# A change to a kernel

A Trainium2 kernel in raw Bass. Each change is traced through the code before it is run; then its result is given, and at the end why.

## The inputs

From the reference program:

~~~python
kernel_name = 'mk_xattn_ffn_d2_seqx_r8_6f5bc6'
~~~

The reference program's inputs, by name, type and shape:

~~~text
x: float32 [4, 256, 256]
ctx_2048: float32 [4, 512, 256]
mask_BxS2_ik0: int32 [4, 512]
L0_xattn_Wq: float32 [256, 256]
L0_xattn_bq: float32 [256]
L0_xattn_Wk: float32 [256, 256]
L0_xattn_bk: float32 [256]
L0_xattn_Wv: float32 [256, 256]
L0_xattn_bv: float32 [256]
L0_xattn_Wo: float32 [256, 256]
L0_xattn_bo: float32 [256]
L0_xattn_ln_gamma: float32 [256]
L0_xattn_ln_beta: float32 [256]
L0_xattn_residual_scale: float32 []
L0_ffn_w_router: float32 [8, 256]
L0_ffn_wg: float32 [8, 640, 256]
L0_ffn_wu: float32 [8, 640, 256]
L0_ffn_wd: float32 [8, 256, 640]
L0_ffn_sg: float32 [2, 640, 256]
L0_ffn_su: float32 [2, 640, 256]
L0_ffn_sd: float32 [2, 256, 640]
L1_xattn_Wq: float32 [256, 256]
L1_xattn_bq: float32 [256]
L1_xattn_Wkv: float32 [256, 512]
L1_xattn_bkv: float32 [512]
L1_xattn_Wp: float32 [256, 256]
L1_xattn_bp: float32 [256]
L1_ffn_Wr: float32 [256, 8]
L1_ffn_Wg: float32 [8, 256, 176]
L1_ffn_Wu: float32 [8, 256, 176]
L1_ffn_Wd: float32 [8, 176, 256]
L1_ffn_Sg: float32 [256, 704]
L1_ffn_Su: float32 [256, 704]
L1_ffn_Sd: float32 [704, 256]
L1_ffn_Wsg: float32 [256, 1]
~~~

## The kernel

This version passes the check below. Parts that the changes do not touch are left out, as marked.

~~~python
import math
from contextlib import ExitStack
import concourse.bass as bass
from concourse import mybir
F32 = mybir.dt.float32
F32R = mybir.dt.float32r
BF16 = mybir.dt.bfloat16
F16 = mybir.dt.float16
I32 = mybir.dt.int32
ALU = mybir.AluOpType
ACT = mybir.ActivationFunctionType
AX = mybir.AxisListType
P = 128
BATCH, SEQ, KEYS, D = 4, 256, 512, 256
H, HD = 16, 16
NT = BATCH * SEQ // P
NK = BATCH * KEYS // P
KT = KEYS // P
QT = SEQ // P
C = D // P
ROW = 32
# ... lines 22 to 25 left out
NE = 8
# ... lines 27 to 34 left out
        self.ring, self.ahead, self.before, self.after = ring, ahead, before, after
        self.reach, self.last = ring // steps, NE + before + after - 1
FFN0 = FeedForward("f0", width=128, steps=5, ring=5, ahead=2, before=1, after=1)
FFN1 = FeedForward("f1", width=128, steps=2, ring=6, ahead=3, before=2, after=1)
WEIGHTS = {}
# ... lines 40 to 45 left out
CUT = WEIGHTS["kv1"][0]
ROWS = {n: i * D for i, n in enumerate(("bv0", "bo0", "gamma", "beta", "bq1", "bk1", "bv1", "bp1"))}
def warm_up(pe, bank, lhs, rhs, matmuls=10):
    for _ in range(matmuls):
        pe.matmul(bank, lhs, rhs, start=True, stop=True)
# ... lines 51 to 54 left out
        self.eng, self.sh = eng, sh
# ... lines 56 to 62 left out
def setup_block(nc, sh, dram, sem):
    with ExitStack() as ctx:
# ... lines 65 to 76 left out
        with nc.Block() as block:
# ... lines 78 to 88 left out
            def _(act):
                act.dma_start(mask_i[:, :], dram["mask"]).then_inc(small_in, 16)
                act.dma_start(sh.rows[:, :], dram["rows"].to_broadcast([P, len(ROWS) * D])).then_inc(small_in, 16)
# ... lines 92 to 146 left out
def transpose_split_pe(pe, sh, turn, source, banks):
    for n in range(2 * C):
        half, c = n // C, n % C
        pe.wait_ge(sh.xn_ready, NT * turn + 4 * half + 4)
# ... lines 151 to 154 left out
def transpose_split_act(act, sh, turn, banks):
    for n in range(2 * C):
        half, c = n // C, n % C
        act.wait_ge(sh.turned, 2 * C * turn + n + 1)
        act.activation(sh.xt_hi[:, c, half * 512:(half + 1) * 512], banks[n][:, :], ACT.Copy).then_inc(sh.hi_ready, 1)
def transpose_split_dve(dve, sh, turn, banks):
    for n in range(2 * C):
        half, c = n // C, n % C
        cols = slice(half * 512, (half + 1) * 512)
        dve.wait_ge(sh.hi_ready, 2 * C * turn + n + 1)
# ... lines 165 to 167 left out
    last = None
# ... lines 169 to 174 left out
def weight(sh, name, c, lo=0, hi=None):
    at, cols = WEIGHTS[name]
    layer, at = (1, at - CUT) if at >= CUT else (0, at)
# ... lines 178 to 180 left out
def norm_dve(dve, step, sh, turn, source, stats, aggr, rstd):
# ... lines 182 to 184 left out
    dve.wait_ge(sh.std_ready, turn + 1)
    step(dve.reciprocal(rstd[:, :], rstd[:, :]))
def norm_act(act, sh, turn, rstd):
    act.wait_ge(sh.std_asked, turn + 1)
    act.activation(rstd[:, :], rstd[:, :], ACT.Sqrt).then_inc(sh.std_ready, 1)
def norm_block(nc, sh, sem, tag, router, experts, dram):
    with ExitStack() as ctx:
        def sb(name, shape, dt=F32):
            return ctx.enter_context(nc.sbuf_tensor(f"{name}_{tag}", shape, dt))
# ... lines 194 to 198 left out
        turn = 2 if router == "r0" else 5
# ... lines 200 to 208 left out
        sums = [sb(f"sums{i}", [P, 2 * NE]) for i in range(4)]
# ... lines 210 to 214 left out
        with nc.Block() as block:
# ... lines 216 to 222 left out
            def _(pe):
                transpose_split_pe(pe, sh, turn, xn, banks)
                pe.wait_ge(sh.hi_ready, 2 * C * (turn + 1))
                pe.wait_ge(sh.lo_ready, 2 * C * (turn + 1))
# ... lines 227 to 239 left out
            def _(act):
# ... lines 241 to 245 left out
                if router == "r1":
                    act.activation(gate[:, :], gate[:, :], ACT.Exp, scale=-1.0).then_inc(answered, 1)
# ... lines 248 to 322 left out
def attention0_block(nc, sh, dram, sem):
    W = QT * P
# ... lines 325 to 329 left out
    with ExitStack() as ctx:
        def sb(name, shape, dt=F32):
            return ctx.enter_context(nc.sbuf_tensor(name, shape, dt))
# ... lines 333 to 342 left out
        proj = [ctx.enter_context(nc.psum_tensor(f"proj{i}", [P, 512], F32)) for i in range(2)]
        score = [ctx.enter_context(nc.psum_tensor(f"score0_{i}", [P, 4, W], F32)) for i in range(2)]
# ... lines 345 to 349 left out
        score_done, clip_done, exp_done, pv_done = sem("score_done"), sem("clip_done"), sem("exp_done"), sem("pv_done")
        zeroed, probs_set, init, outs_done, recip_done = sem("zeroed0"), sem("probs_set"), sem("init0"), sem("outs_done"), sem("recip_done")
        v_done, v_free, turn_done, turn_free = sem("v_done"), sem("v_free"), sem("turn_done0"), sem("turn_free")
        with nc.Block() as block:
            @block.sync
            def _(sp):
                sp.dma_start(ctx_raw[:, :, :], dram["ctx"][0]).then_inc(ctx_in, 16)
                def to_slots(n, half, turn):
                    if turn is not None:
                        sp.wait_ge(slots_in[half], 16 * COPIES * turn)
                    for k, (name, parts) in enumerate((("flat_q", flat_q), ("flat_k", flat_k))):
                        sp.wait_ge(proj_lo, 2 * n + k + 1)
                        for part in range(2):
                            sp.dma_start(flat_parts[name][half, part], parts[part][:, :].bitcast(F32)).then_inc(flat_out[k], 16)
# ... lines 364 to 366 left out
                    for slot in range(SLOTS):
                        for i in range(2):
                            rows = slice(slot * ROW + i * HD, slot * ROW + (i + 1) * HD)
# ... lines 370 to 372 left out
                    for slot in range(SLOTS):
                        rows = slice(slot * ROW, (slot + 1) * ROW)
                        sp.dma_start(keys[half][rows, :, :].bitcast(F32), flat_parts["flat_k"][half, slot % 2].rearrange(
                            "(k r) n -> r k n", r=ROW)).then_inc(slots_in[half], 16)
# ... lines 377 to 391 left out
            def _(pool):
# ... lines 393 to 397 left out
                with pool.Fori(0, BATCH) as b:
                    pool.wait_ge(clip_done, 4 * QUADS * b + 2)
                    pool.sem_inc(clip_turn, 1)
                    pool.tensor_copy(exp_max_now[:, :], sh.exp_max[:, bass.ds(b * KT, KT), 0]).then_inc(max_set, 1)
                    pool.wait_ge(max_set, b + 1)
                    for g in range(QUADS):
                        group = QUADS * b + g
                        for i in range(KT):
                            pool.wait_ge(exp_done, 4 * group + i + 3)
# ... lines 407 to 411 left out
            def _(pe):
                def fill(name, half, tokens):
                    if name == "q0":
                        bank, rhs = proj[0][:, 0:W], lambda c: (sh.xt_hi[:, c, tokens], sh.xt_lo[:, c, tokens])
                    else:
                        bank, rhs = proj[1][:, :], lambda c: (ctx_hi[:, c, :], ctx_lo[:, c, :])
                    three_pass(pe, bank, lambda c: weight(sh, name, c, half * P, (half + 1) * P), rhs,
                               start=True, stop=True).then_inc(proj_done, 1)
                def fill_values(half):
                    for kt in range(KT):
                        rows = slice(kt * P, (kt + 1) * P)
# ... lines 423 to 427 left out
                def scores(quad, i):
                    half, at = quad // 2, quad % 2 * 4
# ... lines 430 to 433 left out
                def weigh(group, quad, i):
                    pe.wait_ge(clip_done, 4 * group + i + 3)
                    for h in range(4):
                        last = pe.matmul(out[quad % 2][h * ROW:(h + 1) * ROW, 0:W],
                                         values[quad // 2][:, i, quad % 2 * 4 + h, :],
                                         probs[i][:, h, :], start=i == 0, stop=i == KT - 1, skip_group_check=True)
                    last.then_inc(pv_done, 1)
# ... lines 441 to 459 left out
                with pe.Fori(0, BATCH) as b:
                    for g in range(QUADS):
                        group, n = QUADS * b + g, 2 * b + g // 2 + 2
                        batch = (b + 1) % BATCH
                        for i in range(3):
                            pe.wait_ge(exp_done, 4 * group + i + 2)
# ... lines 466 to 483 left out
                        pe.wait_ge(exp_done, 4 * group + 5)
# ... lines 485 to 497 left out
            def _(act):
# ... lines 499 to 505 left out
                def copy_outputs(group, par):
                    act.wait_ge(pv_done, 4 * group + 8)
                    act.wait_ge(turn_done, group + 2)
                    act.activation(outs[:, :], out[par][:, 0:W], ACT.Copy).then_inc(outs_done, 1)
                high(0, 0)
                high(1, 1)
                with act.Fori(0, BATCH) as b:
                    for g in range(QUADS):
                        group, par = QUADS * b + g, g % 2
                        for i in range(KT):
# ... lines 516 to 521 left out
                            act.activation(probs[i][:, :, :], score[i % 2][:, :, :], ACT.Exp,
                                           scale=HD ** -0.5).then_inc(exp_done, 1)
# ... lines 524 to 526 left out
            def _(dve):
# ... lines 528 to 533 left out
                def take_values(half, count):
                    dve.wait_ge(v_done, count)
                    at = ROWS["bv0"] + half * P
                    bias = sh.rows[:, at:at + P].rearrange("p (h d) -> p h d", h=H // 2)
                    dve.tensor_tensor(
                        values[half][:, :, :, 0:HD],
                        proj[0][:, :].rearrange("p (k h d) -> p k h d", k=KT, h=H // 2),
                        bias.unsqueeze(1).to_broadcast([P, KT, H // 2, HD]), ALU.add).then_inc(v_free, 1)
# ... lines 542 to 565 left out
                dve.sem_inc(exp_done, 2)
# ... lines 567 to 586 left out
def project_block(nc, sh, sem, tag, name):
    with ExitStack() as ctx:
        def sb(n, shape, dt=F32):
            return ctx.enter_context(nc.sbuf_tensor(f"{n}_{tag}", shape, dt))
# ... lines 591 to 593 left out
        outs = [ctx.enter_context(nc.psum_tensor(f"o_bank{n}_{tag}", [P, 512], F32)) for n in range(4)]
        turn = 1 if name == "o0" else 4
        out_done, beta_added = sem(f"out_done_{tag}"), sem(f"beta_added_{tag}")
        blank, blank_set, rows_blank = sb("blank", [P, 2 * D]), sem(f"blank_set_{tag}"), sem(f"rows_blank_{tag}")
        with nc.Block() as block:
# ... lines 599 to 607 left out
            def _(pe):
                transpose_split_pe(pe, sh, turn, sh.heads, banks)
                for t in range(NT):
                    if t % 4 == 0:
                        pe.wait_ge(sh.hi_ready, 2 * C * turn + C * (t // 4 + 1))
                        pe.wait_ge(sh.lo_ready, 2 * C * turn + C * (t // 4 + 1))
# ... lines 614 to 627 left out
            def _(dve):
# ... lines 629 to 635 left out
                def take(t):
                    dve.wait_ge(out_done, t // 2 + 1)
                    got = outs[t // 2][:, (t % 2) * D:(t % 2 + 1) * D]
# ... lines 639 to 658 left out
class Experts:
    def __init__(self, nc, ctx, sem, ffn):
        w, S, tag = ffn.width, ffn.ring, ffn.name
        def sb(n, shape, dt=F32):
            return ctx.enter_context(nc.sbuf_tensor(f"{n}_{tag}", shape, dt))
# ... lines 664 to 672 left out
        self.place = sb("place", [P, 2, NT], I32)
# ... lines 674 to 693 left out
def experts_block(nc, sh, dram, sem, own):
    ffn = own.ffn
    w, K, S, L, tag = ffn.width, ffn.steps, ffn.ring, ffn.ahead, ffn.name
    HALF = NT * P // 2
    TH = NT // 2
    G = 3
# ... lines 700 to 707 left out
    with ExitStack() as ctx:
        def sb(n, shape, dt=F32):
            return ctx.enter_context(nc.sbuf_tensor(f"{n}_{tag}", shape, dt))
# ... lines 711 to 739 left out
        def nth(step, it=0):
            return it * (GK // S) + (KA + step) // S
        with nc.Block() as block:
# ... lines 743 to 785 left out
            def _(pool):
# ... lines 787 to 793 left out
                for t in range(NT):
                    for i in range(2):
                        pool.indirect_dma_start(
                            back[i][:, t, :], None, all_out,
                            bass.IndirectOffsetOnAxis(ap=own.place[:, i, t:t + 1], axis=0)).then_inc(fetched[t // TH], 16)
# ... lines 799 to 801 left out
            def _(pe):
# ... lines 803 to 829 left out
                def rows_down(l, s):
                    bank, k = row_y[l // K % G], l % K
# ... lines 832 to 883 left out
            def _(act):
                def high(step, s, count, freed):
                    act.wait_ge(raw_in[s], count)
                    act.wait_ge(down_done, freed)
                    act.activation(hi[s][:, :], raw[s][:, :], ACT.Copy).then_inc(w_hi_done, 1)
                def rows_high(i, tile):
                    act.wait_ge(rows_turned, tile + 1)
                    act.activation(rows_hi[i % G][:, :, :].rearrange("p c n -> p (c n)"), turn_bank[:, :],
                                   ACT.Copy).then_inc(rows_hi_done, 1)
                def read_y(i, stored):
                    act.wait_ge(rows_stored[i % G], stored)
                    act.activation(rows_out[i % G][:, :, :].rearrange("p s d -> p (s d)"), row_y[i % G][:, :],
                                   ACT.Copy).then_inc(y_read, 1)
# ... lines 897 to 904 left out
                with act.Fori(0, TILES // G) as it:
                    for l in range(GK):
# ... lines 907 to 912 left out
                        act.activation(third(hid_hi, l), third(hid, l), ACT.Copy).then_inc(hi_done, 1)
# ... lines 914 to 930 left out
            def _(dve):
# ... lines 932 to 944 left out
                def hidden(u, tick, freed):
# ... lines 946 to 949 left out
                    if freed:
                        dve.wait_ge(down_done, freed)
# ... lines 952 to 955 left out
                def add(half, done):
                    dve.wait_ge(down_done, done)
                    for t in range(half * TH, (half + 1) * TH):
                        dve.scalar_tensor_tensor(
                            out=sh.x[:, t, :], in0=y[t // 2][:, (t % 2) * D:(t % 2 + 1) * D],
                            scalar=own.gate[:, t:t + 1], in1=sh.x[:, t, :], op0=ALU.mult,
                            op1=ALU.add).then_inc(added, 1)
                def mix(half, done):
                    tiles = range(half * TH, (half + 1) * TH)
                    dve.wait_ge(fetched[half], 32 * TH)
                    for i in range(2):
# ... lines 967 to 970 left out
                        dve.wait_ge(mixed, done + (i + 1) * len(tiles))
# ... lines 972 to 1006 left out
def keys1_block(nc, sh, dram, sem):
    with ExitStack() as ctx:
        def sb(n, shape, dt=F32):
            return ctx.enter_context(nc.sbuf_tensor(f"{n}_k1", shape, dt))
# ... lines 1011 to 1021 left out
        turn = [ctx.enter_context(nc.psum_tensor(f"turn{i}_k1", [P, 8 * P], BF16)) for i in range(2)]
# ... lines 1023 to 1031 left out
        STEPS = 14
        with nc.Block() as block:
# ... lines 1034 to 1039 left out
            def _(pool):
                pool.sem_inc(ctx_split, 1)
                with pool.Fori(0, BATCH + 1) as b:
                    pool.wait_ge(ctx_in, 16 * b + 16)
                    pool.wait_ge(kv_done, KT * b + 1)
# ... lines 1045 to 1054 left out
            def _(pe):
                pe.sem_inc(kv_done, 1)
                pe.sem_inc(turned, 1)
                def project(batch):
                    pe.wait_ge(ctx_split, batch + 2)
                    for kt in range(KT):
                        rows = slice(kt * P, (kt + 1) * P)
                        pe.wait_ge(kv_read, batch * KT + kt + 1)
# ... lines 1063 to 1067 left out
                with pe.Fori(0, BATCH) as b:
# ... lines 1069 to 1071 left out
                    for n in range(2 * TB):
                        pe.wait_ge(stacked, b * 2 * TB + n + 1)
                        for j in range(2 * KT):
                            hp, kt = 2 * (n % TB) + j // KT, j % KT
                            at = kt * H + 2 * hp
# ... lines 1077 to 1081 left out
            def _(act):
# ... lines 1083 to 1085 left out
                with act.Fori(0, BATCH) as b:
                    act.wait_ge(ints_ready, b + 1)
                    act.wait_ge(turned, b * 2 * TB + 1)
                    act.activation(stage_int[:, :, 0:3, :], scaled[:, :, :].unsqueeze(2).to_broadcast([P, KH, 3, HD]),
                                   ACT.Copy).then_inc(ints_staged, 1)
                    for n in range(2 * TB):
                        act.wait_ge(turned, b * 2 * TB + n + 2)
                        pair = 2 * (n % TB)
                        act.activation((sh.k_stack, sh.ki_stack)[n // TB][:, pair:pair + 2, bass.ds(b * KEYS, KEYS)],
                                       turn[n % 2][:, :].rearrange("p (h k) -> p h k", h=2),
                                       ACT.Copy).then_inc(stacked, 1)
            @block.vector
            def _(dve):
# ... lines 1099 to 1110 left out
                dve.sem_inc(kv_read, KT)
                with dve.Fori(0, BATCH) as b:
                    n = 0
                    def step(ins):
# ... lines 1115 to 1117 left out
                        dve.wait_ge(dve_step, b * STEPS + n)
                    for kt in range(KT):
                        dve.wait_ge(kv_done, b * KT + kt + 2)
                        dve.tensor_tensor(keys[:, kt * H:(kt + 1) * H, :].rearrange("p h d -> p (h d)"),
                                          kv[kt][:, 0:D], sh.rows[:, ROWS["bk1"]:ROWS["bk1"] + D], ALU.add)
                        dve.tensor_tensor(values[:, b * KT + kt, :], kv[kt][:, D:2 * D],
                                          sh.rows[:, ROWS["bv1"]:ROWS["bv1"] + D], ALU.add).then_inc(kv_read, 1)
                    dve.wait_ge(kv_read, KT + (b + 1) * KT)
                    dve.wait_ge(ints_staged, b + 1)
                    step(dve.tensor_reduce(scale[:, :], keys[:, :, :], AX.X, ALU.max, apply_absolute_value=True))
# ... lines 1128 to 1132 left out
                    dve.tensor_copy(sh.k_scale[:, bass.ds(b * KT, KT), :], scale[:, :].rearrange("p (k h) -> p k h", k=KT))
# ... lines 1134 to 1145 left out
                    assert n == STEPS
                    dve.sem_inc(stage_done, 1)
                vstep = Chain(dve, sh)
                dve.tensor_reduce(v_most[:, :], values[:, :, :].rearrange("p k j -> p j k"), AX.X, ALU.max,
# ... lines 1150 to 1157 left out
def queries1_block(nc, sh, sem):
    with ExitStack() as ctx:
        def sb(n, shape, dt=F32):
            return ctx.enter_context(nc.sbuf_tensor(f"{n}_q1", shape, dt))
        TH = NT * H
        queries = sh.heads[:, :, :].rearrange("p t (h d) -> p (t h) d", h=H)
        inverse = sb("inverse", [P, TH])
        stage = sb("stage", [P, TH, 4, HD], BF16)
        bank = [ctx.enter_context(nc.psum_tensor(f"q_bank{i}", [P, 512], F32)) for i in range(4)]
        turn = [ctx.enter_context(nc.psum_tensor(f"turn{i}_q1", [P, 8 * P], BF16)) for i in range(2)]
        q_done, staged, turned, stacked = sem("q_done"), sem("staged_q1"), sem("turned_q1"), sem("stacked_q1")
        with nc.Block() as block:
            @block.tensor
            def _(pe):
                for t in range(NT):
                    cols = slice(t * P, (t + 1) * P)
                    last = three_pass(pe, bank[t // 2][:, (t % 2) * D:(t % 2 + 1) * D],
# ... lines 1175 to 1178 left out
                for n in range(TH // 16):
# ... lines 1180 to 1182 left out
                    for j in range(8):
                        pair = 8 * n + j
                        last = pe.transpose(turn[n % 2][:, j * P:(j + 1) * P],
# ... lines 1186 to 1189 left out
            def _(act):
                for n in range(TH // 16):
                    act.wait_ge(turned, n + 1)
                    act.activation(sh.q_stack[:, 8 * n:8 * n + 8, :],
                                   turn[n % 2][:, :].rearrange("p (h k) -> p h k", h=8),
                                   ACT.Copy).then_inc(stacked, 1)
            @block.vector
            def _(dve):
                step = Chain(dve, sh)
                def take(t):
                    dve.wait_ge(q_done, t // 2 + 1)
                    return dve.scalar_tensor_tensor(
                        out=sh.heads[:, t, :], in0=bank[t // 2][:, (t % 2) * D:(t % 2 + 1) * D], scalar=HD ** -0.5,
                        in1=sh.bq1_scaled[:, :], op0=ALU.mult, op1=ALU.add)
                step.each((dve.memset(stage[:, :, 3, :], 0.0), dve.memset(sh.q_stage[:, :, 3, :], 0.0)))
                for half in range(2):
# ... lines 1206 to 1208 left out
                    step(dve.tensor_reduce(scale, queries[:, own, :], AX.X, ALU.max, apply_absolute_value=True))
# ... lines 1210 to 1213 left out
                    step.each(dve.tensor_scalar(stage[:, own, part, :], queries[:, own, :], MAGIC, -MAGIC,
                                                ALU.add, ALU.add) for part in range(3))
                    dve.sem_inc(staged, 1)
                    now, parts = queries[:, own, :], sh.q_stage[:, own, :, :]
                    step(dve.tensor_scalar(now, now, MAGIC, -MAGIC, ALU.add, ALU.add))
                    step(dve.tensor_tensor(now, now, scale.unsqueeze(2).to_broadcast([P, TH // 2, HD]), ALU.mult))
                    step(dve.tensor_copy(parts[:, :, 0, :], now))
                    step(dve.tensor_tensor(now, now, parts[:, :, 0, :], ALU.subtract))
                    step(dve.tensor_copy(parts[:, :, 1, :], now))
                    step(dve.tensor_tensor(parts[:, :, 2, :], now, parts[:, :, 1, :], ALU.subtract))
                step(dve.tensor_scalar(sh.q_scale_neg[:, :, 0], sh.q_scale[:, :, 0], -1.0, None, ALU.mult))
def attention1_block(nc, sh, sem):
    PAIRS, HALF = H // 2, NT // 2
    GROUPS = 2 * PAIRS
    CHUNKS = NK
    UNITS = HALF * NK * P // 512
# ... lines 1230 to 1242 stand in the diff
        v_sums = sb("v_sums", [P, 2, 2, H, HD], F16)
        v_pairs = exps[EXPS - 1][:, :, :].bitcast(F16).rearrange("p a (m i h d) -> p (a m) i h d", m=2, i=2, h=H)
# ... lines 1245 to 1325 stand in the diff
                def weigh(first):
                    group, c = first // CHUNKS, first % CHUNKS
                    pe.wait_ge(round_done, first + 2)
                    for shifted in (True, False) if c % 8 == 6 else (True,):
                        for i in range(2):
                            for h in range(2):
# ... lines 1332 to 1338 stand in the diff
                    last.then_inc(pv_done, 1)
                for n in range(UNITS):
                    look_scores(n, (1, 0))
                for n in range(UNITS, AHEAD):
                    if n == UNITS:
# ... lines 1344 to 1368 stand in the diff
                    p, half = pair_half(group)
                    rows = slice(half * HALF, (half + 1) * HALF)
                    stage = sh.q_stage[:, :, :, :].rearrange("p (t h) a d -> p t h a d", h=H)[
                        :, rows, 2 * p:2 * p + 2, 3, 0:9].rearrange("p t h (a b) -> p t h b a", b=3)
                    scale = sh.q_scale_neg[:, :, 0].rearrange("p (t h) -> p t h", h=H)[:, rows, 2 * p:2 * p + 2]
                    def over(tile):
                        return tile[:, :, :].unsqueeze(3).to_broadcast([P, HALF, 2, 3])
                    pool.wait_ge(top_done, group + 1)
                    pool.tensor_tensor(shift[:, :, :], top[:, :, :], scale, ALU.mult).then_inc(shift_set, 1)
                    pool.wait_ge(shift_set, 6 * group + 1)
                    pool.tensor_scalar(shift[:, :, :], shift[:, :, :], 1.0, LN255, ALU.mult, ALU.add).then_inc(shift_set, 1)
                    pool.wait_ge(shift_set, 6 * group + 2)
                    pool.tensor_copy(stage[:, :, :, 0, :], over(shift)).then_inc(shift_set, 1)
                    pool.wait_ge(shift_set, 6 * group + 3)
                    pool.tensor_tensor(rest[:, :, :], shift[:, :, :], stage[:, :, :, 0, 0], ALU.subtract).then_inc(shift_set, 1)
                    pool.wait_ge(shift_set, 6 * group + 4)
# ... lines 1385 to 1389 left out
                def scale_heads(group):
                    p, half = pair_half(group)
                    pool.wait_ge(heads_done, group + 1)
                    own = sh.heads[:, half * HALF:(half + 1) * HALF, p * 2 * HD:(p + 1) * 2 * HD]
                    pool.tensor_tensor(own, own, sh.v_scale[:, p * 2 * HD:(p + 1) * 2 * HD].unsqueeze(1).to_broadcast(
                        [P, HALF, 2 * HD]), ALU.mult).then_inc(scaled, 1)
                pool.memset(sum_col[:, :], 0.0).then_inc(init, 1)
                pool.tensor_tensor(fold[:, :], sh.ident[:, 0:2 * ROW], sh.ident[:, 2 * ROW:4 * ROW], ALU.add).then_inc(init, 1)
                pool.memset(back[:, :], -SHIFT).then_inc(init, 1)
                pool.wait_ge(init, 3)
                pool.memset(sum_col[:, HD:HD + 1], 1.0).then_inc(init, 1)
                v_four = sh.v_int[:, :, :, 0:HD].rearrange("p (m s i) h d -> p m s i h d", s=2, i=2)
                for i in range(2):
                    pool.tensor_tensor(v_pairs[:, :, i, :, :], v_four[:, :, 0, i, :, :], v_four[:, :, 1, i, :, :],
                                       ALU.subtract).then_inc(init, 1)
                pool.wait_ge(init, 6)
                v_two = v_pairs.rearrange("p (q m) i h d -> p q m i h d", m=2)
                for q in range(2):
                    pool.tensor_tensor(v_sums[:, q, :, :, :], v_two[:, q, 0, :, :, :], v_two[:, q, 1, :, :, :],
                                       ALU.add).then_inc(init, 1)
                pool.wait_ge(init, 8)
                set_shift(0)
                for step in range(STEPS):
                    pool.wait_ge(exp_done, 2 * step + 2)
                    if step >= ROUNDED:
                        pool.wait_ge(pv_done, (step - ROUNDED) // 2 + 1)
                    pool.tensor_scalar(rounded[step % ROUNDED][:, :, :], exps[step % EXPS][:, :, :], 1.0,
# ... lines 1417 to 1423 stand in the diff
            @block.scalar
            def _(act):
                act.wait_ge(init, 8)
                for step in range(STEPS + TAKE_AT + 1):
                    group, c = step // CHUNKS, step % CHUNKS
                    if step < STEPS:
                        if step >= EXPS:
                            act.wait_ge(sums_done, 2 * ((step - EXPS) // 2) + 2)
# ... lines 1432 to 1451 stand in the diff
                        dve.wait_ge(look_read, at + 1)
                        if group:
# ... lines 1454 to 1468 stand in the diff
                    own = sh.heads[:, half * HALF:(half + 1) * HALF, p * 2 * HD:(p + 1) * 2 * HD].rearrange(
                        "p t (h d) -> p t h d", h=2)
                    dve.tensor_tensor(own, got[:, :, :, 0:HD], recip[:, :, :].unsqueeze(3).to_broadcast(
                        [P, HALF, 2, HD]), ALU.mult).then_inc(look_read, 1)
                    dve.wait_ge(look_read, at + 1)
                    dve.sem_inc(heads_done, 1)
                for n in range(AHEAD):
                    if n == UNITS:
                        take_queries(0)
                    reduce(n)
                for step in range(STEPS):
                    if step + AHEAD < GROUPS * UNITS:
# ... lines 1481 to 1487 stand in the diff
def store_block(nc, sh, out, sem):
    stored = sem("stored")
    with nc.Block() as block:
        @block.sync
        def _(sp):
            sp.dma_start(out, sh.x[:, :, :]).then_inc(stored, 16)
            sp.wait_ge(stored, 16)
def build_program(nc, dram, out):
    with ExitStack() as ctx:
        def sb(name, shape, dt=F32):
            return ctx.enter_context(nc.sbuf_tensor(name, shape, dt))
        def sem(name):
            return ctx.enter_context(nc.semaphore(name))
        sh = Shared()
        sh.dve_step, sh.dve_steps = sem("dve_step"), 0
        sh.std_asked, sh.std_ready, sh.xn_ready, sh.turned, sh.hi_ready, sh.lo_ready = (
            sem(n) for n in ("std_asked", "std_ready", "xn_ready", "xn_turned", "hi_ready", "lo_ready"))
        sh.x, sh.heads = sb("x", [P, NT, D]), sb("heads", [P, NT, D])
        w1_hi, w1_lo = sb("w1_hi", [P, WCOLS - CUT], F32R), sb("w1_lo", [P, WCOLS - CUT], F32R)
        sh.xt_hi, sh.xt_lo = sb("xt_hi", [P, C, NT * P], F32R), sb("xt_lo", [P, C, NT * P], F32R)
        sh.rows, sh.rs, sh.rs_bo = sb("rows", [P, len(ROWS) * D]), sb("rs", [P, 1]), sb("rs_bo", [P, D])
        sh.bq1_scaled = sb("bq1_scaled", [P, D])
        sh.bias_q0, sh.bias_k0 = sb("bias_q0", [P, C]), sb("bias_k0", [P, C])
        sh.exp_max, sh.exp_min = sb("exp_max", [P, NK, 1]), sb("exp_min", [P, 1])
        sh.ident, sh.ident_bf, sh.ident_half = sb("ident", [P, P]), sb("ident_bf", [P, P], BF16), sb("ident_half", [P, P], F16)
        sh.priority = sb("priority", [P, NE])
        sh.before_me, sh.all_ones = sb("before_me", [P, P], BF16), sb("all_ones", [P, P], BF16)
        sh.tile_no = sb("tile_no", [P, TILES])
        sh.rows_in = nc.dram_tensor("expert_rows_in", (TILES + 3, TILE // P, P, D), F32, kind="Internal").ap()
        sh.rows_out = nc.dram_tensor("expert_rows_out", (TILES + 1, TILE // P, P, D), F32, kind="Internal").ap()
        with ExitStack() as first:
            w0_hi = first.enter_context(nc.sbuf_tensor("w0_hi", [P, CUT], F32R))
            w0_lo = first.enter_context(nc.sbuf_tensor("w0_lo", [P, CUT], F32R))
# ... lines 1521 to 1524 left out
            experts = Experts(nc, first, sem, FFN0)
            norm_block(nc, sh, sem, "n1", "r0", experts, dram)
            experts_block(nc, sh, dram, sem, experts)
        with ExitStack() as second:
            def sb2(name, shape, dt=F32):
                return second.enter_context(nc.sbuf_tensor(name, shape, dt))
            sh.k_stack, sh.ki_stack = (sb2(n, [P, H // 2, NK * P], BF16) for n in ("k_stack", "ki_stack"))
            sh.v_int, sh.v_scale = sb2("v_int", [P, NK, H, ROW], F16), sb2("v_scale", [P, D])
            sh.k_scale = sb2("k_scale", [P, NK, H])
            keys1_block(nc, sh, dram, sem)
            sh.q_stack = sb2("q_stack", [P, NT * H // 2, P], BF16)
# ... lines 1536 to 1554 left out
def _layout(np, a):
# ... lines 1556 to 1566 left out
    T["rows"] = np.concatenate([a["L0_xattn_bv"], a["L0_xattn_bo"], a["L0_xattn_ln_gamma"], a["L0_xattn_ln_beta"],
# ... lines 1568 to 1576 left out
    slots.append(_slots(np, a["L1_ffn_Sg"], a["L1_ffn_Su"], a["L1_ffn_Sd"], FFN1.width))
# ... lines 1578 to 1594 left out
~~~

## The check

Each version is built for the chip and then run in the instruction-level simulator with its race detector on. The run must end, and the outputs must be finite and agree with the reference within bounds. A version can fail by a data race, a semaphore race, a deadlock, NaN or inf, wrong values, a read of memory that it has not written, or a refusal by the build. The simulator fills memory that was never written with NaN and refuses most reads of bytes that still belong to an earlier tile.

## Change 1, to the kernel above

~~~diff
--- before.py
+++ after.py
@@ -1230,13 +1230,14 @@
     STEPS = GROUPS * CHUNKS
     AHEAD = CHUNKS + 5
     QW = HALF * P
-    EXPS, ROUNDED = 4, 4
-    TURN_AT, OUT_AT, TAKE_AT = 14, 6, 3
+    EXPS, ROUNDED, SCORES = 4, 6, 3
+    TURN_AT, OUT_AT, TAKE_AT = 14, 6, 1
     with ExitStack() as ctx:
         def sb(n, shape, dt=F32):
             return ctx.enter_context(nc.sbuf_tensor(f"{n}_a1", shape, dt))
         exps = [sb(f"exps{i}", [P, 2, QW]) for i in range(EXPS)]
-        rounded = [sb(f"rounded{i}", [P, 2, QW], F16) for i in range(ROUNDED)]
+        rounded = [sb(f"rounded{i}", [P, 2, QW], F16) for i in range(ROUNDED - 2)]
+        rounded += [sh.rows[:, i * QW:(i + 1) * QW].bitcast(F16).rearrange("p (h q) -> p h q", h=2) for i in range(2)]
         q_now = [sb(f"q_now{i}", [P, QW], BF16) for i in range(2)]
         most = [sb(f"most{i}", [P, HALF, 2, UNITS // HALF]) for i in range(2)]
         top, shift, rest = (sb(n, [P, HALF, 2]) for n in ("top", "shift", "rest"))
@@ -1245,81 +1246,86 @@
         taken, recip, back = sb("taken", [P, QW]), sb("recip", [P, HALF, 2]), sb("back", [P, QW], F16)
         sum_col, fold = sb("sum_col", [P, ROW]), sb("fold", [P, 2 * ROW])
         look = [ctx.enter_context(nc.psum_tensor(f"look{i}", [P, 2, 512], F32)) for i in range(2)]
-        score = [ctx.enter_context(nc.psum_tensor(f"score1_{i}", [P, 512], F32)) for i in range(2)]
-        out = [ctx.enter_context(nc.psum_tensor(f"out1_{i}", [P, 512], F32)) for i in range(2)]
+        score = [ctx.enter_context(nc.psum_tensor(f"score1_{i}", [P, 512], F32)) for i in range(SCORES)]
+        out = ctx.enter_context(nc.psum_tensor("out1", [P, 512], F32))
         look_done, look_read, top_done, shift_set = (sem(f"{n}_a1") for n in ("look_done", "look_read", "top_done", "shift_set"))
         score_done, exp_done, round_done = sem("score_done_a1"), sem("exp_done_a1"), sem("round_done")
         sums_done, pv_done, out_taken, heads_done, scaled = (
             sem(f"{n}_a1") for n in ("sums_done", "pv_done", "out_taken", "heads_done", "scaled"))
         init, recip_done = sem("init_a1"), sem("recip_done_a1")
-        def looks_before(step):
-            if step < 0:
-                return 0
-            return (min(step + AHEAD, GROUPS * UNITS) + 1 + min((step + CHUNKS - 1 - TURN_AT) // CHUNKS, GROUPS - 1)
-                    + max((step + CHUNKS - 1 - OUT_AT) // CHUNKS - 1, 0))
-        def turn_place(group):
-            if group == 0:
-                return UNITS
-            step = CHUNKS * (group - 1) + TURN_AT
-            return looks_before(step) + (step + AHEAD < GROUPS * UNITS)
-        def out_place(group):
-            step = CHUNKS * (group + 1) + OUT_AT
-            return looks_before(step) + (step + AHEAD < GROUPS * UNITS)
-        def look_place(n):
-            return n + (n >= UNITS) if n < AHEAD else looks_before(n - AHEAD)
+        fills = [("look", n) for n in range(UNITS)] + [("turn", 0)] + [("look", n) for n in range(UNITS, AHEAD)]
+        same_bank = set()
+        for step in range(STEPS):
+            group, c = step // CHUNKS, step % CHUNKS
+            if step + AHEAD < GROUPS * UNITS:
+                if c == OUT_AT + 1 and group:
+                    same_bank.add(len(fills))
+                fills.append(("look", step + AHEAD))
+            if c == TURN_AT and group + 1 < GROUPS:
+                fills.append(("turn", group + 1))
+            if c == OUT_AT + 1 and group:
+                fills.append(("out", group - 1))
+        fills.append(("out", GROUPS - 1))
+        place, bank_of, freed, last_in, now = {}, {}, {}, {}, 1
+        for at, fill in enumerate(fills):
+            now = now if at in same_bank else 1 - now
+            place[fill], bank_of[fill], freed[fill] = at, now, last_in.get(now, -1) + 1
+            last_in[now] = at
         def pair_half(group):
             return group % PAIRS, group // PAIRS
         with nc.Block() as block:
             @block.tensor
             def _(pe):
                 def look_scores(n, heads):
-                    (p, half), at = pair_half(n // UNITS), look_place(n)
+                    (p, half), fill = pair_half(n // UNITS), ("look", n)
                     t, kc = half * HALF + n % UNITS // KT, n % KT
-                    if at >= 2:
-                        pe.wait_ge(look_read, at - 1)
+                    if freed[fill]:
+                        pe.wait_ge(look_read, freed[fill])
                     for h in heads:
                         rows = slice(64 * h, 64 * h + 64)
-                        last = pe.matmul(look[at % 2][:, h, :], sh.q_stack[rows, t * PAIRS + p, :],
+                        last = pe.matmul(look[bank_of[fill]][:, h, :], sh.q_stack[rows, t * PAIRS + p, :],
                                          sh.k_stack[rows, p, kc * 512:(kc + 1) * 512], start=True, stop=True)
-                    if heads[-1] == 0:
+                    if len(heads) == 2 or heads[0] == 0:
                         last.then_inc(look_done, 1)
                 def turn_queries(group):
-                    (p, half), at = pair_half(group), turn_place(group)
-                    pe.wait_ge(look_read, at - 1)
+                    (p, half), fill = pair_half(group), ("turn", group)
+                    pe.wait_ge(look_read, freed[fill])
                     pe.wait_ge(shift_set, 6 * group + 6)
-                    bank = look[at % 2][:, 0, 0:QW // 2].bitcast(BF16)
+                    bank = look[bank_of[fill]][:, 0, 0:QW // 2].bitcast(BF16)
                     for t in range(HALF):
                         row = (half * HALF + t) * H + 2 * p
                         last = pe.transpose(bank[:, t * P:(t + 1) * P],
                                             sh.q_stage[:, row:row + 2, :, :].rearrange("p h a d -> p (h a d)"),
                                             sh.ident_bf[:, :])
                     last.then_inc(look_done, 1)
-                def fold_out(group):
-                    at = out_place(group)
-                    pe.wait_ge(look_read, at - 1)
-                    pe.wait_ge(out_taken, group + 1)
-                    for t in range(HALF):
-                        last = pe.matmul(look[at % 2][:, 0, t * 2 * ROW:(t + 1) * 2 * ROW], taken[:, t * P:(t + 1) * P],
+                def fold_out(group, tiles):
+                    fill = ("out", group)
+                    if tiles[0] == 0:
+                        pe.wait_ge(look_read, freed[fill])
+                        pe.wait_ge(out_taken, group + 1)
+                    for t in tiles:
+                        last = pe.matmul(look[bank_of[fill]][:, 0, t * 2 * ROW:(t + 1) * 2 * ROW], taken[:, t * P:(t + 1) * P],
                                          fold[:, :], start=t == 0, stop=True, skip_group_check=True)
-                    last.then_inc(look_done, 1)
+                    if tiles[-1] == HALF - 1:
+                        last.then_inc(look_done, 1)
                 def scores(step, h):
-                    group, c = step // CHUNKS, step % CHUNKS
-                    if step:
-                        pe.wait_ge(exp_done, 2 * step - 1 + h)
+                    group, c, n = step // CHUNKS, step % CHUNKS, 2 * step + h
+                    if n >= SCORES:
+                        pe.wait_ge(exp_done, n - SCORES + 1)
                     if c == 0 and h == 0:
-                        pe.wait_ge(look_read, turn_place(group) + 1)
+                        pe.wait_ge(look_read, place["turn", group] + 1)
                     rows = slice(64 * h, 64 * h + 64)
-                    pe.matmul(score[h][:, :], sh.ki_stack[rows, group % PAIRS, c * P:(c + 1) * P],
+                    pe.matmul(score[n % SCORES][:, :], sh.ki_stack[rows, group % PAIRS, c * P:(c + 1) * P],
                               q_now[group % 2][rows, :], start=True, stop=True).then_inc(score_done, 1)
                 def sums(first, part):
                     group = first // CHUNKS
                     pe.wait_ge(exp_done, 2 * first + 4)
-                    if first % CHUNKS == 0 and part == 0 and group >= 2:
-                        pe.wait_ge(out_taken, group - 1)
+                    if first % CHUNKS == 0 and part == 0 and group:
+                        pe.wait_ge(out_taken, group)
                     for i in range(2):
                         for h in range(2):
                             rows = slice((2 * i + h) * ROW, (2 * i + h + 1) * ROW)
-                            last = pe.matmul(out[group % 2][rows, part * 256:(part + 1) * 256], sum_col[:, :],
+                            last = pe.matmul(out[rows, part * 256:(part + 1) * 256], sum_col[:, :],
                                              exps[(first + i) % EXPS][:, h, part * 256:(part + 1) * 256],
                                              start=first % CHUNKS == 0 and part == 0, stop=False, skip_group_check=True)
                     last.then_inc(sums_done, 1)
@@ -1332,7 +1338,7 @@
                                 rows, head = slice((2 * i + h) * ROW, (2 * i + h + 1) * ROW), 2 * (group % PAIRS) + h
                                 if not shifted:
                                     rows = slice(rows.start, rows.start + HD)
-                                last = pe.matmul(out[group % 2][rows, :],
+                                last = pe.matmul(out[rows, :],
                                                  sh.v_int[:, c + i, head, :] if shifted else v_sums[:, c // 8, i, head, :],
                                                  rounded[(first + i) % ROUNDED][:, h, :] if shifted else back[:, :],
                                                  start=False, stop=c == CHUNKS - 2 and not shifted, skip_group_check=True)
@@ -1344,25 +1350,31 @@
                         turn_queries(0)
                     look_scores(n, (1, 0))
                 pe.wait_ge(init, 8)
-                for step in range(STEPS + 3):
+                for step in range(STEPS + 4):
+                    group, c = step // CHUNKS, step % CHUNKS
                     ahead = step + AHEAD < GROUPS * UNITS
-                    if ahead:
-                        look_scores(step + AHEAD, (1,))
                     if step < STEPS:
                         scores(step, 0)
                     if ahead:
-                        look_scores(step + AHEAD, (0,))
+                        look_scores(step + AHEAD, (1, 0))
                     if step < STEPS:
                         scores(step, 1)
-                    if 2 <= step < STEPS + 2:
+                    if 2 <= step < STEPS + 2 and (c not in (2, 3) or group in (0, GROUPS)):
                         sums((step - 2) // 2 * 2, (step - 2) % 2)
-                    if step >= 3 and step % 2 == 1:
+                    elif c == 3 and step < STEPS:
+                        sums(step - 3, 0)
+                        sums(step - 3, 1)
+                    if c == 1 and group:
                         weigh(step - 3)
-                    if step % CHUNKS == TURN_AT and step // CHUNKS + 1 < GROUPS:
-                        turn_queries(step // CHUNKS + 1)
-                    if step % CHUNKS == OUT_AT and step > CHUNKS:
-                        fold_out(step // CHUNKS - 1)
-                fold_out(GROUPS - 1)
+                    if c % 2 == 0 and c != 2 and 4 <= step < STEPS:
+                        weigh(step - 4)
+                    if c == TURN_AT and group + 1 < GROUPS:
+                        turn_queries(group + 1)
+                    if c == OUT_AT and 0 < group < GROUPS:
+                        fold_out(group - 1, (0, 1))
+                    if c == OUT_AT + 1 and 0 < group < GROUPS:
+                        fold_out(group - 1, (2, 3))
+                fold_out(GROUPS - 1, range(HALF))
             @block.gpsimd
             def _(pool):
                 def set_shift(group):
@@ -1417,7 +1429,7 @@
                                        -SHIFT if step // 2 % 2 else SHIFT, ALU.mult, ALU.add).then_inc(round_done, 1)
                     if step % CHUNKS == TURN_AT - 3 and step // CHUNKS + 1 < GROUPS:
                         set_shift(step // CHUNKS + 1)
-                    if step % CHUNKS == OUT_AT + 3 and step > CHUNKS:
+                    if step % CHUNKS == OUT_AT + 4 and step > CHUNKS:
                         scale_heads(step // CHUNKS - 1)
                 scale_heads(GROUPS - 1)
                 pool.wait_ge(scaled, GROUPS)
@@ -1432,20 +1444,20 @@
                             act.wait_ge(round_done, step - EXPS + 1)
                         for h in range(2):
                             act.wait_ge(score_done, 2 * step + h + 1)
-                            act.activation(exps[step % EXPS][:, h, :], score[h][:, :], ACT.Exp,
+                            act.activation(exps[step % EXPS][:, h, :], score[(2 * step + h) % SCORES][:, :], ACT.Exp,
                                            scale=sh.k_scale[:, c, 2 * (group % PAIRS) + h:2 * (group % PAIRS) + h + 1]
                                            ).then_inc(exp_done, 1)
                     if c == TAKE_AT and group >= 1:
                         act.wait_ge(pv_done, group * CHUNKS // 2)
                         if group >= 2:
-                            act.wait_ge(look_done, out_place(group - 2) + 1)
-                        act.activation(taken[:, :], out[(group - 1) % 2][:, :], ACT.Copy).then_inc(out_taken, 1)
+                            act.wait_ge(look_done, place["out", group - 2] + 1)
+                        act.activation(taken[:, :], out[:, :], ACT.Copy).then_inc(out_taken, 1)
             @block.vector
             def _(dve):
                 def reduce(n):
-                    at = look_place(n)
+                    at = place["look", n]
                     dve.wait_ge(look_done, at + 1)
-                    dve.tensor_reduce(most[n // UNITS % 2][:, n % UNITS // KT, :, n % KT], look[at % 2][:, :, :], AX.X,
+                    dve.tensor_reduce(most[n // UNITS % 2][:, n % UNITS // KT, :, n % KT], look[bank_of["look", n]][:, :, :], AX.X,
                                       ALU.max).then_inc(look_read, 1)
                     if n % UNITS == UNITS - 1:
                         group = n // UNITS
@@ -1454,15 +1466,15 @@
                             dve.wait_ge(shift_set, 6 * group)
                         dve.tensor_reduce(top[:, :, :], most[group % 2][:, :, :, :], AX.X, ALU.max).then_inc(top_done, 1)
                 def take_queries(group):
-                    at = turn_place(group)
+                    at = place["turn", group]
                     dve.wait_ge(look_done, at + 1)
                     if group >= 2:
                         dve.wait_ge(score_done, 2 * CHUNKS * (group - 1))
                     dve.tensor_copy(q_now[group % 2][:, :],
-                                    look[at % 2][:, 0, 0:QW // 2].bitcast(BF16)).then_inc(look_read, 1)
+                                    look[bank_of["turn", group]][:, 0, 0:QW // 2].bitcast(BF16)).then_inc(look_read, 1)
                 def finish(group):
-                    (p, half), at = pair_half(group), out_place(group)
-                    got = look[at % 2][:, 0, 0:2 * ROW * HALF].rearrange("p (t h d) -> p t h d", t=HALF, h=2)
+                    (p, half), at = pair_half(group), place["out", group]
+                    got = look[bank_of["out", group]][:, 0, 0:2 * ROW * HALF].rearrange("p (t h d) -> p t h d", t=HALF, h=2)
                     dve.wait_ge(look_done, at + 1)
                     dve.reciprocal(recip[:, :, :], got[:, :, :, HD]).then_inc(recip_done, 1)
                     dve.wait_ge(recip_done, group + 1)
@@ -1481,7 +1493,7 @@
                         reduce(step + AHEAD)
                     if step % CHUNKS == TURN_AT and step // CHUNKS + 1 < GROUPS:
                         take_queries(step // CHUNKS + 1)
-                    if step % CHUNKS == OUT_AT and step > CHUNKS:
+                    if step % CHUNKS == OUT_AT + 1 and step > CHUNKS:
                         finish(step // CHUNKS - 1)
                 finish(GROUPS - 1)
                 dve.wait_ge(scaled, GROUPS)
~~~

### Trace

1. Inventory, in diff order.
- Constants: ROUNDED 4 to 6, SCORES = 3 added, TAKE_AT 3 to 1.
- `rounded`: four own tiles plus two F16 views of `sh.rows`.
- PSUM: `score` has 3 tiles, `out` 1 tile, `look` is unchanged.
- The `looks_before` family is replaced by the `fills` list and the tables `place`, `bank_of`, `freed`.
- PE helpers `look_scores`, `turn_queries`, `fold_out` (now split by tiles), `scores`, `sums`, `weigh` use the new tables and the single `out`.
- The PE main loop runs STEPS + 4 trips with new conditions for `sums`, `weigh` and `fold_out`.
- Pool: `scale_heads` moves to OUT_AT + 4. ACT: score slot by `% SCORES`, take at c == 1. DVE: table lookups, `finish` at OUT_AT + 1.

2. Sizes. NK = 4*512/128 = 16, so CHUNKS = 16. PAIRS = 8, GROUPS = 16, STEPS = 256, HALF = 4, QW = 512, UNITS = 4*16*128/512 = 16, AHEAD = 21. PSUM: `look` is 2 tiles of 4 KiB (4 banks), `score` 3 banks, `out` 1 bank, 8 in all. The Trainium skill's PSUM page gives 8 banks of 2 KiB, so this fits exactly.

3. Do the `sh.rows` views fit, and is that memory dead? `sh.rows` is 2048 fp32 per partition. The views take columns 0:512 and 512:1024, each 1024 F16 values, shaped [P, 2, 512]. Those columns hold bv0, bo0, gamma and beta, and `T["rows"]` names all four as `L0_xattn` parameters. bq1 to bp1 start at 1024 and stay intact. The later "p1" projection's reads are in left-out lines. The printed names point to layer 0 only, so no conflict is shown. Pool writes each view before PE reads it, through `round_done`.

4. Does the fill table agree with issue order? Places are look 0..15 at 0..15, turn 0 at 16, look 16..20 at 17..21, look 21 at 22. For group 1, PE at step 22 issues look 43, then `fold_out(0, (0, 1))`. At step 23 it issues look 44, then `fold_out(0, (2, 3))`, which increments `look_done`. `same_bank` keeps look 44 in look 43's bank, so the out fill has the other bank across both steps. Look 44 waits for place(43)+1 reads. The out fill waits for look 42's read, and look 42 was the last in its bank. DVE does reduce(43), reduce(44), finish(0), the same order as the table. Look 45 takes look 44's bank after its read, and look 46 waits for place(out 0)+1. At group 15 there is no look at c = 7 (231 + 21 = 252 is the last such look, in group 14), and out 14 simply flips from turn 15. The counts agree.

5. Score ring. n = 2*step + h, slot n % 3, and PE waits `exp_done >= n-2` for n >= 3. That is the completion of exp n-3, which read the same slot. ACT reads `score[(2 * step + h) % SCORES]` after `score_done >= n+1`. This closes on those two waits.

6. Is the single `out` bank safe at a group change? At step 16, `sums(14, 0)` and `weigh(12)`. At step 17, `sums(14, 1)` and `weigh(14)`, making `pv_done` 8. ACT at step 17 waits for `pv_done >= 8`, copies, and increments `out_taken` to 1. PE step 18 does no sums. Step 19 issues `sums(16, 0)`, which waits `out_taken >= 1`, then `sums(16, 1)`. `weigh(16)` comes at step 20, behind the sums that carry `start=True`. The matmuls execute in order on PE, so the clearing of bits comes first.

7. Can that delay stall ACT? ACT step 18 needs `sums_done >= 2*(14//2)+2 = 16`, reached at PE step 17. ACT step 20 needs 18, reached at PE step 19. PE's `scores(19, 1)`, n = 39, needs `exp_done >= 37`, that is step 18 h 0, which depends only on the 16. `sums(16, ·)` needs `exp_done >= 36`, reached by step 17. No cycle here.

8. Rounded ring of 6. Pool step 22 overwrites slot 4, used by chunk 16. It waits `pv_done >= (22-6)//2+1 = 9`, which is `weigh(16)` at PE step 20. `weigh(16)` needs `round_done >= 18`, given by Pool step 17. Slot reuse is guarded and reachable.

9. Does every even chunk get exactly one `weigh`? The lines are `if c == 1 and group: weigh(step - 3)` and `if c % 2 == 0 and c != 2 and 4 <= step < STEPS: weigh(step - 4)`.
- Group 0: steps 4, 6, ..., 14 give firsts 0, 2, ..., 10. Step 16 (c = 0) gives 12, step 17 gives 14. Eight calls.
- Group 1: steps 20, 22, ..., 30 give 16 to 26, step 32 gives 28, step 33 gives 30. Eight calls.
- Group 15: steps 244, 246, ..., 254 give 240 to 250. First 252 would come at step 256, where c = 0, but `step < STEPS` reads 256 < 256 and is false. Step 257 has c = 1 and group = 16, so `weigh(254)` is issued.
So `weigh(252)` is never issued.

10. Do the remaining trips supply it? Step 258 has c = 2 and is excluded, and step 259 has c = 3 and is odd. Nothing else calls `weigh`. Each call ends in one `last.then_inc(pv_done, 1)`, with the shifted loop inside it. The final `pv_done` is therefore 15*8 + 7 = 127.

11. Who waits on the last count? ACT's loop runs to `STEPS + TAKE_AT + 1` = 258 trips, the last being step 257 with group 16 and c = 1. There it does `act.wait_ge(pv_done, group * CHUNKS // 2)`, that is 128. The value stops at 127, so the copy to `taken` and the sixteenth `out_taken` never happen. PE then reaches `fold_out(GROUPS - 1, range(HALF))` and blocks on `out_taken >= 16`. DVE's `finish(15)` blocks on `look_done`, and Pool's `scale_heads(15)` on `heads_done >= 16`.

12. Does something stop earlier? Pool's largest `pv_done` wait is at step 255: (255-6)//2+1 = 125, below 127. The end sums are complete: steps 256 and 257 give `sums(254, 0)` and `sums(254, 1)`. ACT at group 15 waits for 120, met by `weigh(238)` at step 241. Pool's `scale_heads` at c = 10 follows `finish` at c = 7. All engines come as far as the tail.

13. Weighing. Bank, slot and ring handling close on their waits. The riskiest new memory, the `sh.rows` views, shows no conflict in the printed lines. The missing `weigh(252)` is certain on every schedule, and the ACT wait for 128 bars the run before any output could be compared. The forecast is a hang at the end of the second attention, with ACT, PE, DVE and Pool all waiting.

Verdict before the run: it deadlocks (chance of passing: 3 in 100).

### Result

The version deadlocked.

~~~text
DeadlockException: Deadlock detected!
simulate(): machine quiescent with 24 timeline(s) still parked — deadlock:
  The program has branches, so an instruction said to be still to come may never run.
  Core 0: ACT is stuck at I-11243 (EventSemaphore, just before kernel.py:1454): pv_done_a1 (Sem203) is 127 and must be >= 128. Everything found on this core that adds to it has run; PE I-8644 (Matmult, kernel.py:1341) is the last in program order.
  Core 0: PL is stuck at I-9665 (TensorTensor, kernel.py:1406): heads_done_a1 (Sem205) is 15 and must be >= 16. DVE I-11947 (EventSemaphore, just after kernel.py:1483) would add 1, but comes 2 instructions after I-11943, where DVE is stuck
~~~

## Trying a fix

Step 9 of the trace found this fault: its unissued `weigh(252)` leaves `pv_done_a1` at 127 where ACT must see 128. Pool's `heads_done_a1` of 15 against 16 follows from that. The repair can issue that call once, after `weigh(250)` and before `weigh(254)`, by letting the upper bound admit step 256.

~~~diff
--- before.py
+++ after.py
@@ -1367,5 +1367,5 @@
                     if c == 1 and group:
                         weigh(step - 3)
-                    if c % 2 == 0 and c != 2 and 4 <= step < STEPS:
+                    if c % 2 == 0 and c != 2 and 4 <= step <= STEPS:
                         weigh(step - 4)
                     if c == TURN_AT and group + 1 < GROUPS:
~~~

Step 256 now has c = 0 and issues `weigh(252)`; step 257 issues `weigh(254)`, and step 258 is still excluded by c = 2. That gives 16*8 = 128. The new call waits for `round_done` 254, set by Pool step 253, which needs only `pv_done` 124, already supplied. Bank and ring counts are unchanged. The remaining risk is that the hang hid a wrong value, above all from the `sh.rows` views, whose later readers may stand in left-out lines. Chance of passing: 88 in 100.

The patched version passed the check.

The patch cures the fault: the missing products are issued and the change stays whole. A `weigh(252)` at step 257, ahead of `weigh(254)`, would do too. The run confirms the count and the final values; it was not run on a chip. The forecast's "needs only `pv_done` 124" is false: Pool step 253 also waits at `pool.wait_ge(exp_done, 2 * step + 2)`, for 508.

## Why change 1 failed

The rule comes from the code: a wait completes only if enough increments are issued, and each `weigh` call gives one. Before the change, `step >= 3 and step % 2 == 1` over STEPS + 3 trips drained every pair of chunks, the last at step 257 with `weigh(254)`. A chip would hang too: the code holds no other increment, and the Trainium skill's page on debugging hangs lists unsatisfiable semaphore waits as a cause.

The trace in hindsight. Step 9 decided it by listing the calls of group 15, and steps 10 and 11 carried the count to ACT's last wait. Step 7 is false where it says that the exp of step 18 depends only on `sums_done` 16: ACT also waits for `round_done` 15 and for `score_done`, and it comes behind the wait for `pv_done` 8 at step 17. Those counts are all supplied, so its finding of no cycle holds. Step 3 rested on left-out lines for the "p1" reads of `sh.rows` and inferred dead columns from the printed `L0_xattn` names. The pass of the patched version settles in the simulator that the views, the three-slot score ring, the single `out` bank and the fill table held. That PE and DVE block as step 11 says is likely, since the message gives no PE wait and only says that DVE is stuck.

To carry over. When a software-pipelined loop gets a new issue schedule, list the drain trips past the last step and count the calls of each helper against the final semaphore wait. Check a bound such as `step < STEPS` on any work that is issued several steps late.
